# A change to a kernel

A Trainium2 kernel in Tile for eight cores. Each change is traced through the code before it is run; then its result is given, and at the end why.

## The inputs

From the reference program:

~~~python
kernel_name = 'mk_flamingo_gated_d1_seqx_r4_a84ed0'
~~~

The reference program's inputs, by name, type and shape, before any split over the cores:

~~~text
x: bfloat16 [1, 2048, 256]
ctx_768: bfloat16 [1, 1601, 192]
g_xattn: bfloat16 [1]
g_ffn: bfloat16 [1]
L0_xattn_Wq: bfloat16 [256, 256]
L0_xattn_bq: bfloat16 [256]
L0_xattn_Wk: bfloat16 [192, 256]
L0_xattn_bk: bfloat16 [256]
L0_xattn_Wv: bfloat16 [192, 256]
L0_xattn_bv: bfloat16 [256]
L0_xattn_W1: bfloat16 [256, 512]
L0_xattn_b1: bfloat16 [512]
L0_xattn_W2: bfloat16 [512, 256]
L0_xattn_b2: bfloat16 [256]
L0_ffn_Wg: bfloat16 [256, 16]
L0_ffn_bg: bfloat16 [16]
L0_ffn_w1: bfloat16 [16, 256, 256]
L0_ffn_b1: bfloat16 [16, 1]
L0_ffn_w2: bfloat16 [16, 256, 256]
L0_ffn_b2: bfloat16 [16, 1]
L0_ffn_w3: bfloat16 [16, 256, 256]
L0_ffn_b3: bfloat16 [16, 1]
~~~

## The kernel

This version passes the check below. Parts that the changes do not touch are left out, as marked.

~~~python
import concourse.tile as tile
from concourse import mybir
from concourse.kernels.custom_comms.mesh import tile_mesh_allgather_device
F32 = mybir.dt.float32
BF16 = mybir.dt.bfloat16
I32 = mybir.dt.int32
ALU = mybir.AluOpType
ACT = mybir.ActivationFunctionType
AX = mybir.AxisListType
GROUPS = [list(range(8))]
NTOK = 256
NKEY = 1601
# ... lines 13 to 15 left out
CAP = 64
R = 24
C = 32
# ... lines 19 to 21 left out
class CountingPE:
    def __init__(self, pe):
        self.pe, self.cols = pe, 0.0
    def matmul(self, out, lhsT, rhs, **kw):
        n = 1
        for d in rhs.shape[1:]:
            n *= d
        self.cols += n * lhsT.shape[0] / 128
        return self.pe.matmul(out, lhsT=lhsT, rhs=rhs, **kw)
    def transpose(self, out, in_, ident):
        self.cols += in_.shape[0] * in_.shape[0] / 128
        return self.pe.transpose(out, in_, ident)
def input_shard_spec():
    return {"x": (None, ("core_a", "core_b", "hbm"), None)}
def robust(tc, nc, ins, out, P, Q):
    V, S, G, T = nc.vector, nc.scalar, nc.gpsimd, nc.tensor
    C = 64
    with (
        tc.sbuf_pool(name="r_const", bufs=1) as cp,
        tc.sbuf_pool(name="r_work", bufs=1) as wp,
        tc.sbuf_pool(name="r_rot", bufs=3) as rp,
        tc.psum_pool(name="r_ps", bufs=2) as pp,
    ):
# ... lines 45 to 61 left out
        nc.sync.dma_start(out=wv_b[64:65], in_=ins[P + "bv"].unsqueeze(0))
# ... lines 63 to 68 left out
        G.memset(w1p[:], 0.0)
# ... lines 70 to 77 left out
        nc.sync.dma_start(out=b2r[:], in_=ins[P + "b2"].unsqueeze(0))
# ... lines 79 to 81 left out
        bgv = ins[Q + "bg"].unsqueeze(1)
# ... lines 83 to 92 left out
        for n in ("w1", "w2", "w3"):
# ... lines 94 to 99 left out
            we.append(w)
        idf = cp.tile([128, 128], F32, name="r_idf")
        G.memset(idf[:], 0.0)
        G.affine_select(out=idf[:], in_=idf[:], compare_op=ALU.not_equal, fill=1.0, base=0,
                        pattern=[[-1, 128]], channel_multiplier=1)
        idb = cp.tile([128, 128], BF16, name="r_idb")
        V.tensor_copy(idb[:], idf[:])
        pi = cp.tile([128, 1], I32, name="r_pi")
        G.iota(pi[:], pattern=[[0, 1]], base=0, channel_multiplier=1)
        par_i = cp.tile([128, 2], I32, name="r_par_i")
        V.tensor_scalar(out=par_i[:, 1:2], in0=pi[:], scalar1=4, scalar2=1,
                        op0=ALU.logical_shift_right, op1=ALU.bitwise_and)
        par = cp.tile([128, 2], F32, name="r_par")
        V.tensor_copy(par[:, 1:2], par_i[:, 1:2])
        V.tensor_scalar(out=par[:, 0:1], in0=par[:, 1:2], scalar1=-1.0, scalar2=1.0, op0=ALU.mult, op1=ALU.add)
        low = cp.tile([128, 2], F32, name="r_low")
        G.memset(low[:], 0.0)
        G.memset(low[0:64, 0:1], 1.0)
        G.memset(low[64:128, 1:2], 1.0)
        smask = cp.tile([128, 8, 8], F32, name="r_smask")
        G.memset(smask[:], 1.0)
        G.affine_select(out=smask[:], in_=smask[:], compare_op=ALU.is_ge, fill=0.0, base=0,
                        pattern=[[-16, 8], [0, 8]], channel_multiplier=1)
        G.affine_select(out=smask[:], in_=smask[:], compare_op=ALU.is_ge, fill=0.0, base=15,
                        pattern=[[16, 8], [0, 8]], channel_multiplier=-1)
        e16 = cp.tile([128, 16], F32, name="r_e16")
        V.tensor_reduce(out=e16[:], in_=idf[:].rearrange("p (s e) -> p e s", e=16), axis=AX.X, op=ALU.add)
        esum = cp.tile([128, 8, 16], BF16, name="r_esum")
        V.tensor_copy(esum[:], e16[:].unsqueeze(1).to_broadcast([128, 8, 16]))
        iot = cp.tile([128, 64], F32, name="r_iot")
        G.iota(iot[:], pattern=[[1, 64]], base=0, channel_multiplier=0, allow_small_or_imprecise_dtypes=True)
# ... lines 131 to 133 left out
        G.memset(on256[:], 1.0)
# ... lines 135 to 137 left out
        S.activation(tg[:], gx_b[:], ACT.Tanh)
# ... lines 139 to 147 left out
        V.tensor_copy(wg[:], wg_b[:].unsqueeze(2).to_broadcast([128, 2, 8, 16]))
        ebr = cp.tile([1, 2, 16, 64], BF16, name="r_ebr")
        V.tensor_copy(ebr[:], eb[:].unsqueeze(3).to_broadcast([1, 2, 16, 64]))
        def ln_stats(src, name):
# ... lines 152 to 157 left out
            S.activation(rs[:], mv[:, :, 1], ACT.Ln, bias=epsc[:])
            S.activation(rs[:], rs[:], ACT.Exp, scale=-0.5)
# ... lines 160 to 162 left out
        for t in range(2):
            V.tensor_scalar(out=xn[:, t, :], in0=x_sb[:, t, :], scalar1=mv1[:, t, 0:1], scalar2=rs1[:, t : t + 1],
                            op0=ALU.subtract, op1=ALU.mult)
# ... lines 166 to 173 left out
        for j in range(2):
# ... lines 175 to 177 left out
            for b in range(2):
                V.tensor_scalar(out=qbd[:, j, b, :], in0=qp[:, j, :], scalar1=bq[:, j : j + 1],
                                scalar2=par[:, b : b + 1], op0=ALU.add, op1=ALU.mult)
        ctA = wp.tile([128, KT * 128], BF16, name="r_ctA")
        ctB = wp.tile([65, KT * 128], BF16, name="r_ctB")
        G.memset(ctB[64:65, :], 1.0)
        kT = wp.tile([128, 2, KT * 128], BF16, name="r_kT")
        vA = wp.tile([128, KT, NH, 32], BF16, name="r_vA")
        G.memset(vA[:, :, :, 16:32], 1.0)
        for c in range(4):
# ... lines 188 to 196 left out
            S.copy(ctB[0:64, k0 * 128 : k0 * 128 + n], tA[0:64, 1, 0:n])
# ... lines 198 to 211 left out
        G.memset(onk[:], 1.0)
# ... lines 213 to 216 left out
        for t in range(2):
            for h in range(NH):
                j, a, b = h // 8, h % 8 // 2, h % 2
                for c in range(4):
# ... lines 221 to 224 left out
                    V.tensor_reduce(out=mx[:, t, h, c : c + 1], in_=mp[:, 0:n], axis=AX.X, op=ALU.max)
            with nc.allow_low_precision("a maximum in bf16"):
                V.tensor_reduce(out=mxr[:, t, :], in_=mx[:, t], axis=AX.X, op=ALU.max)
# ... lines 228 to 238 left out
        def scores(us):
# ... lines 240 to 249 left out
            pt = rp.tile([128, 3, 512], BF16, name="r_pt")
            S.activation(pt[0:kn, 0 : len(us)], sc[0:kn, 0 : len(us)], ACT.Exp, scale=0.25)
# ... lines 252 to 280 left out
        for m in range(4):
# ... lines 282 to 284 left out
            V.tensor_scalar(out=hT[:, m, :], in0=hp[:, m, :], scalar1=b1c[:, m : m + 1], scalar2=0.0,
                            op0=ALU.add, op1=ALU.max)
        x1 = wp.tile([128, 2, 256], F32, name="r_x1")
        yp = pp.tile([128, 2, 256], F32, tag="r_sm", name="r_yp")
        for t in range(2):
# ... lines 290 to 293 left out
            V.scalar_tensor_tensor(out=x1[:, t, :], in0=yp[:, t, :], scalar=tg[:, 0:1], in1=x_sb[:, t, :],
                                   op0=ALU.mult, op1=ALU.add)
        mv2, rs2 = ln_stats(x1, "ln2")
        xf = wp.tile([128, 2, 256], F32, name="r_xf")
        xb = wp.tile([128, 2, 256], BF16, name="r_xb")
        for t in range(2):
            V.tensor_scalar(out=xf[:, t, :], in0=x1[:, t, :], scalar1=mv2[:, t, 0:1], scalar2=rs2[:, t : t + 1],
                            op0=ALU.subtract, op1=ALU.mult)
        V.tensor_copy(xb[:], xf[:])
        xfT = wp.tile([128, 2, 256], F32, name="r_xfT")
        tpf = pp.tile([128, 2, 256], F32, tag="r_sm", name="r_tpf")
        for d in range(2):
            for t in range(2):
                T.transpose(tpf[:, d, t * 128 : t * 128 + 128], xf[:, t, d * 128 : d * 128 + 128], idf[:])
# ... lines 308 to 313 left out
        V.tensor_scalar(out=lg[:], in0=lp[:], scalar1=bgc[:], scalar2=None, op0=ALU.add)
        send = wp.tile([128, 72], F32, name="r_send")
        cur = lg
        for r in range(8):
            V.max(out=send[:, 8 * r : 8 * r + 8], in_=cur[:])
            if r < 7:
                nxt = rp.tile([128, 256], F32, name="r_mr")
# ... lines 321 to 324 left out
        V.tensor_scalar(out=nmx[:], in0=send[:, 0:1], scalar1=-1.0, scalar2=None, op0=ALU.mult)
        V.memset(send[:, 64:72], 0.0)
        junk = wp.tile([128, 256], F32, name="r_junk")
        S.activation(junk[:], lg[:], ACT.Exp, bias=nmx[:], accum_out=send[:, 64:65])
        recv = wp.tile([128, 8, 72], F32, name="r_recv")
        tile_mesh_allgather_device(tc, recv[:], send[:], "R p f -> S p R f", replica_groups=GROUPS)
        gm = wp.tile([128, 1], F32, name="r_gm")
        V.tensor_reduce(out=gm[:], in_=recv[:, :, 0], axis=AX.X, op=ALU.max)
        ngm = wp.tile([128, 1], F32, name="r_ngm")
        V.tensor_scalar(out=ngm[:], in0=gm[:], scalar1=-1.0, scalar2=None, op0=ALU.mult)
        w8 = wp.tile([128, 8], F32, name="r_w8")
        S.activation(w8[:], recv[:, :, 0], ACT.Exp, bias=ngm[:])
        V.tensor_tensor(out=w8[:], in0=w8[:], in1=recv[:, :, 64], op=ALU.mult)
        den = wp.tile([128, 1], F32, name="r_den")
        V.tensor_reduce(out=den[:], in_=w8[:], axis=AX.X, op=ALU.add)
        V.reciprocal(den[:], den[:])
        pr = wp.tile([128, 256], F32, name="r_pr")
        S.activation(pr[:], lg[:], ACT.Exp, bias=ngm[:])
        V.tensor_scalar(out=pr[:], in0=pr[:], scalar1=den[:], scalar2=None, op0=ALU.mult)
        own3 = wp.tile([128, 8, 8], F32, name="r_own3")
        V.tensor_tensor(out=own3[:], in0=send[:, 0:64].rearrange("p (s j) -> p s j", j=8), in1=smask[:], op=ALU.mult)
        own = wp.tile([128, 8], F32, name="r_own")
        V.tensor_reduce(out=own[:], in_=own3[:].rearrange("p s j -> p j s"), axis=AX.X, op=ALU.add)
        cnt = wp.tile([128, 8], F32, name="r_cnt")
        for j in range(8):
            cj = rp.tile([128, 8, 64], F32, name="r_cj")
            V.tensor_scalar(out=cj[:], in0=recv[:, :, 0:64], scalar1=own[:, j : j + 1], scalar2=0.0,
                            op0=ALU.is_gt, op1=ALU.add, accum_out=cnt[:, j : j + 1])
        selc = wp.tile([128, 8], F32, name="r_selc")
        sel1 = wp.tile([128, 1], F32, name="r_sel1")
        V.tensor_scalar(out=selc[:], in0=cnt[:], scalar1=float(CAP), scalar2=0.0, op0=ALU.is_lt, op1=ALU.add,
                        accum_out=sel1[:])
# ... lines 357 to 361 left out
        V.tensor_scalar(out=nm1[:], in0=np_[:, 0:1], scalar1=-1.0, scalar2=None, op0=ALU.add)
        oh = wp.tile([128, 64], F32, name="r_oh")
        thr = wp.tile([128, 1], F32, name="r_thr")
        V.tensor_scalar(out=oh[:], in0=iot[:], scalar1=nm1[:], scalar2=None, op0=ALU.is_equal)
        V.tensor_tensor(out=oh[:], in0=oh[:], in1=send[:, 0:64], op=ALU.mult)
        V.tensor_reduce(out=thr[:], in_=oh[:], axis=AX.X, op=ALU.add)
        has = wp.tile([128, 1], F32, name="r_has")
        V.tensor_scalar(out=has[:], in0=nm1[:], scalar1=0.0, scalar2=None, op0=ALU.is_ge)
        msk = wp.tile([128, 256], F32, name="r_msk")
        V.tensor_scalar(out=msk[:], in0=lg[:], scalar1=thr[:], scalar2=has[:], op0=ALU.is_ge, op1=ALU.mult)
        cum = wp.tile([128, 256], F32, name="r_cum")
        V.tensor_tensor_scan(out=cum[:], data0=on256[:], data1=msk[:], initial=0.0, op0=ALU.mult, op1=ALU.add)
        slot = wp.tile([128, 256], F32, name="r_slot")
        V.tensor_tensor(out=slot[:], in0=cum[:], in1=msk[:], op=ALU.mult)
        tps = pp.tile([128, 2, 2, 16], F32, tag="r_sm", name="r_tps")
        for t in range(2):
            T.transpose(tps[:, 0, t, :], slot[0:16, t * 128 : t * 128 + 128], idf[0:16, 0:16])
            T.transpose(tps[:, 1, t, :], pr[0:16, t * 128 : t * 128 + 128], idf[0:16, 0:16])
        sp = wp.tile([128, 2, 2, 16], F32, name="r_sp")
        V.tensor_copy(sp[:], tps[:])
        prb = wp.tile([128, 2, 16], BF16, name="r_prb")
        V.tensor_copy(prb[:], tps[:, 1])
        io1 = cp.tile([128, 64], F32, name="r_io1")
        V.tensor_scalar(out=io1[:], in0=iot[:], scalar1=1.0, scalar2=None, op0=ALU.add)
        Sb = wp.tile([128, 2, 16, 64], BF16, name="r_Sb")
        for t in range(2):
            V.tensor_tensor(out=Sb[:, t], in0=io1[:].unsqueeze(1).to_broadcast([128, 16, 64]),
                            in1=sp[:, 0, t, :].unsqueeze(2).to_broadcast([128, 16, 64]), op=ALU.is_equal)
        xs = wp.tile([128, 2, 1024], BF16, name="r_xs")
        h1 = wp.tile([128, 2, 1024], BF16, name="r_h1")
        h2 = wp.tile([128, 2, 1024], BF16, name="r_h2")
# ... lines 393 to 396 left out
        for i in range(8):
            for t in range(2):
                T.matmul(vps[:, i, :], lhsT=Sb[:, t, 2 * i : 2 * i + 2, :].rearrange("p e s -> p (e s)"),
                         rhs=prb[:, t, 2 * i : 2 * i + 2], start=(t == 0), stop=(t == 1), skip_group_check=True)
        vt = wp.tile([128, 8], F32, name="r_vt")
        V.tensor_scalar(out=vt[:], in0=vps[:, :, 0], scalar1=low[:, 0:1], scalar2=None, op0=ALU.mult)
        V.scalar_tensor_tensor(out=vs[:], in0=vps[:, :, 1], scalar=low[:, 1:2], in1=vt[:], op0=ALU.mult, op1=ALU.add)
        for c in range(2):
            cs = slice(512 * c, 512 * c + 512)
            gp = pp.tile([128, 2, 512], F32, tag="r_big", name="r_gp")
            for d in range(2):
                for t in range(2):
                    T.matmul(gp[:, d, :], lhsT=xb[:, t, d * 128 : d * 128 + 128],
                             rhs=Sb[:, t, 8 * c : 8 * c + 8, :].rearrange("p e s -> p (e s)"),
                             start=(t == 0), stop=(t == 1))
            V.tensor_copy(xs[:, :, cs], gp[:])
            src = xs
            for l, dst in ((0, h1), (1, h2)):
# ... lines 415 to 425 left out
                S.activation(dst[:, :, cs], lp_[:], ACT.Relu)
                src = dst
            y3 = pp.tile([128, 4, 256], F32, tag="r_big", name="r_y3")
            for e in range(8):
                for k in range(2):
                    T.matmul(y3[64 * (e % 2) : 64 * (e % 2) + 64, e // 2, :],
                             lhsT=h2[:, k, 512 * c + 64 * e : 512 * c + 64 * e + 64],
                             rhs=we[2][:, 8 * c + e, k, :], start=(k == 0), stop=(k == 1), skip_group_check=True)
            for i in range(4):
                I = 4 * c + i
                V.tensor_scalar(out=yS[:, I, :], in0=y3[:, i, :], scalar1=b3c[:, I : I + 1], scalar2=vs[:, I : I + 1],
                                op0=ALU.add, op1=ALU.mult)
            stp = pp.tile([128, 4, 256], BF16, tag="r_sm", name="r_stp")
            for i in range(4):
                for t in range(2):
                    T.transpose(stp[:, i, t * 128 : t * 128 + 128],
                                Sb[:, t, 8 * c + 2 * i : 8 * c + 2 * i + 2, :].rearrange("p e s -> p (e s)"), idb[:])
            S.copy(ST[:, 4 * c : 4 * c + 4, :], stp[:])
        op = pp.tile([128, 2, 256], F32, tag="r_sm", name="r_op")
        res = wp.tile([128, 2, 256], BF16, name="r_res")
        for t in range(2):
# ... lines 447 to 449 left out
            V.scalar_tensor_tensor(out=res[:, t, :], in0=op[:, t, :], scalar=tg[:, 1:2], in1=x1[:, t, :],
                                   op0=ALU.mult, op1=ALU.add)
        every = wp.tile([128, 8, 512], BF16, name="r_every")
        tile_mesh_allgather_device(tc, every[:], res[:].rearrange("p t d -> p (t d)"), "R p f -> S p R f", replica_groups=GROUPS)
# ... lines 454 to 467 left out
def fast(tc, nc, ins, out, P, Q, flag):
    V, S, G, T = nc.vector, nc.scalar, nc.gpsimd, CountingPE(nc.tensor)
    S.preload_act_table_set("natural_log_exp_and_others")
    with (
        tc.sbuf_pool(name="const", bufs=1) as cp,
        tc.sbuf_pool(name="work", bufs=1) as wp,
        tc.sbuf_pool(name="rot", bufs=3) as rp,
        tc.manual_schedule(),
    ):
# ... lines 477 to 487 left out
        load_ctx(S, 0, 2)
        nc.sync.dma_start(out=wk[:], in_=ins[P + "Wk"].rearrange("(k p) d -> p k d", p=96))
        S.dma_start(out=wq[:], in_=ins[P + "Wq"].rearrange("(k p) d -> p k d", p=128))
        nc.sync.dma_start(out=bqr[0:1], in_=ins[P + "bq"].unsqueeze(0))
# ... lines 492 to 496 left out
        G.memset(idb[:], 0.0)
        G.affine_select(out=idb[:], in_=idb[:], compare_op=ALU.not_equal, fill=1.0, base=0,
                        pattern=[[-1, 128]], channel_multiplier=1)
        pi = cp.tile([128, 1], I32, name="pi")
        G.iota(pi[:], pattern=[[0, 1]], base=0, channel_multiplier=1)
# ... lines 502 to 507 left out
        G.memset(vA[:, :, :, 16:17], 1.0)
# ... lines 509 to 518 left out
        nc.sync.dma_start(out=b1r[:], in_=ins[P + "b1"].unsqueeze(0))
# ... lines 520 to 522 left out
        nc.sync.dma_start(out=b2r[:], in_=ins[P + "b2"].unsqueeze(0))
# ... lines 524 to 537 left out
        idf = cp.tile([128, 128], F32, name="idf")
        G.tensor_copy(idf[:], idb[:])
        tri = cp.tile([128, 128], BF16, name="tri")
        G.affine_select(out=tri[:], in_=onb[:, 0:128], compare_op=ALU.is_ge, fill=0.0, base=0,
                        pattern=[[1, 128]], channel_multiplier=-1)
        def blockmask(name, n, w):
            t = cp.tile([128, n], F32, name=name)
            G.memset(t[:], 1.0)
            G.affine_select(out=t[:], in_=t[:], compare_op=ALU.is_ge, fill=0.0, base=0,
                            pattern=[[-w, n]], channel_multiplier=1)
            G.affine_select(out=t[:], in_=t[:], compare_op=ALU.is_ge, fill=0.0, base=w - 1,
# ... lines 549 to 553 left out
        G.memset(blk[:], 0.0)
        for j in range(2):
            G.tensor_copy(blk[:, j, 8 * j : 8 * j + 8], smask[:])
        iot = cp.tile([128, 25], F32, name="iot")
        G.iota(iot[:], pattern=[[1, 25]], base=0, channel_multiplier=0, allow_small_or_imprecise_dtypes=True)
        io1 = cp.tile([128, C], BF16, name="io1")
        G.iota(io1[:], pattern=[[1, C]], base=1, channel_multiplier=0, allow_small_or_imprecise_dtypes=True)
        send = wp.tile([128, 28], F32, name="send")
        G.memset(send[:], 0.0)
        G.memset(send[:, 0:1], 3.0e38)
# ... lines 564 to 568 left out
        G.memset(b1g[:], 0.0)
        G.memset(b2g[:], 0.0)
# ... lines 571 to 573 left out
        ebr = cp.tile([128, 2, 2, 8, C], BF16, name="ebr")
        G.memset(ebr[:], 0.0)
# ... lines 576 to 581 left out
        xb = wp.tile([128, 2, 256], BF16, name="xb")
        lgr = wp.tile([128, 2, 8, 16], F32, name="lgr")
        lgt = lgr[:, :, 0, :]
        lg = wp.tile([128, 2, 24 + 128], F32, name="lg")
        recv = wp.tile([128, 8, 28], F32, name="recv")
        nmx = wp.tile([128, 1], F32, name="nmx")
        class LN:
# ... lines 589 to 598 left out
            def rstd_a(self):
                S.activation(self.rs[:], self.mv[:, 1:2], ACT.Ln, bias=epsc[:])
            def rstd_b(self):
                S.activation(self.rs[:], self.rs[:], ACT.Exp, scale=-0.5)
            def apply(self, dst, src):
                V.tensor_scalar(out=dst, in0=src, scalar1=self.mv[:, 0:1], scalar2=self.rs[:],
                                op0=ALU.subtract, op1=ALU.mult)
        with tc.psum_pool(name="ps", bufs=2) as pp:
            def sm(shape, dt, name):
                return pp.tile(shape, dt, tag="sm", name=name)
            class QHalf:
# ... lines 610 to 622 left out
                def proj(self, j):
# ... lines 624 to 629 left out
                    V.tensor_tensor(out=qbd[:, t, j], in0=qp[:].unsqueeze(1).to_broadcast([128, 2, 128]),
                                    in1=par[:].unsqueeze(2).to_broadcast([128, 2, 128]), op=ALU.mult)
            def warm(dst, n, start=True):
                w = dst.shape[-1]
                while n >= 64:
                    c = int(min(w, n))
                    T.matmul(dst[:, 0:c], lhsT=onb[:, 0:128], rhs=onb[:, 0:c], start=start, stop=True,
                             skip_group_check=True)
                    n -= c
            class KV:
# ... lines 640 to 643 left out
                def trans(self, part=None, act=False):
# ... lines 645 to 660 left out
                    if act:
                        S.copy(ctT[:, :, self.cs], tA[:, :, 0:n])
                    else:
                        V.tensor_copy(ctT[:, :, self.cs], tA[:, :, 0:n])
                def key(self, j, act=False):
# ... lines 666 to 669 left out
                    if act:
                        S.copy(kT[:, j, self.cs], kp[:, 0 : self.n])
# ... lines 672 to 685 left out
            def scores(n, hf, us):
# ... lines 687 to 689 left out
                for h in range(2):
                    for i, (kp, j, a) in enumerate(us):
                        k, jj = (2 * kp + h, j) if kp < 6 else (12, h)
                        T.matmul(sc[0:kn, i, 2 * h : 2 * h + 2, :],
                                 lhsT=kT[32 * a : 32 * a + 32, jj, k * 128 : k * 128 + kn],
                                 rhs=qbd[32 * a : 32 * a + 32, hf, jj], start=True, stop=True, skip_group_check=True)
                pt = rp.tile([128, w, 4, 128], BF16, name=f"pt{w}")
                S.activation(pt[0:kn, 0 : len(us)], sc[0:kn, 0 : len(us)], ACT.Exp, scale=0.25)
                avq.append((hf, us, pt, kn))
            def av():
                hf, us, pt, kn = avq.pop(0)
                first = False
                for i, (kp, j, a) in enumerate(us):
                    for h in range(2):
                        k, jj = (2 * kp + h, j) if kp < 6 else (12, h)
                        if hf not in accs:
                            full = pp.tile([128, 512], F32, tag="acc", name="acc", bufs=1)
                            accs[hf] = full[:, 0 : NH * 17].rearrange("p (h d) -> p h d", d=17)
                            spare[hf] = full[:, NH * 17 : 512]
                            first = True
                        for b in range(2):
                            hd = 8 * jj + 2 * a + b
                            T.matmul(accs[hf][:, hd, :], lhsT=pt[0:kn, i, 2 * h + b, :], rhs=vA[0:kn, k, hd, :],
                                     start=first, stop=False, skip_group_check=True)
                            first = False
            class Tail:
                def __init__(self, t):
                    self.t = t
                    self.ln = LN(f"ln2{t}")
                    self.rcp = rp.tile([128, NH, 1], F32, name="rcp")
                    self.at = rp.tile([128, NH, 16], BF16, name="at")
                    self.aT = rp.tile([128, 2, 128], BF16, name="aT")
                    self.hT = rp.tile([128, 4, 128], BF16, name="hT")
                    self.x1T = rp.tile([128, 2, 128], F32, name="x1T")
                def norm(self):
                    acc = accs[self.t]
                    V.reciprocal(self.rcp[:], acc[:, :, 16:17])
                    V.tensor_tensor(out=self.at[:], in0=acc[:, :, 0:16], in1=self.rcp[:].to_broadcast([128, NH, 16]),
# ... lines 728 to 733 left out
                def hidden(self, h, act):
# ... lines 735 to 742 left out
                    if act:
                        S.activation(self.hT[:, 2 * h : 2 * h + 2, :], hp[:], ACT.Relu)
# ... lines 745 to 768 left out
                def out_dim(self, d, act):
# ... lines 770 to 778 left out
                    if d == 1:
                        if act:
                            S.copy(self.x1T[:], yT[:])
# ... lines 782 to 785 left out
                def logits(self):
# ... lines 787 to 789 left out
                    V.tensor_scalar(out=lgr[:, self.t], in0=lp[:].unsqueeze(1).to_broadcast([128, 8, 16]),
                                    scalar1=self.ln.rs[:], scalar2=None, op0=ALU.mult)
                def spread(self):
                    lr = sm([128, 128], F32, "lr")
                    T.transpose(lr[:], lgr[:, self.t].rearrange("p s e -> p (s e)"), idf[:])
                    V.tensor_copy(lg[:, self.t, 24:152], lr[:])
                def sort(self, r):
# ... lines 797 to 801 left out
                    if r < 2:
                        n_ = self.cur.shape[-1]
                        nxt = rp.tile([128, 152], F32, name="mr")
# ... lines 805 to 807 left out
                def lnx(self):
                    self.ln.apply(xb[:, self.t, :], x1[:, self.t, :])
            def gate_a():
                V.tensor_scalar(out=ge[:], in0=gx_b[:], scalar1=2.0, scalar2=80.0, op0=ALU.mult, op1=ALU.min)
            def gate_b():
                S.activation(ge[:], ge[:], ACT.Exp)
            def gate_c():
                V.tensor_scalar(out=ge[:], in0=ge[:], scalar1=1.0, scalar2=None, op0=ALU.add)
                V.reciprocal(ge[:], ge[:])
                V.tensor_scalar(out=tg[:], in0=ge[:], scalar1=-2.0, scalar2=1.0, op0=ALU.mult, op1=ALU.add)
# ... lines 818 to 820 left out
            def setup_b1():
# ... lines 822 to 824 left out
                V.tensor_tensor(out=b1g[0:1], in0=bp[:], in1=b1r[:], op=ALU.add)
            def setup_wg():
# ... lines 827 to 830 left out
                V.scalar_tensor_tensor(out=wgc[:], in0=wgm[:].unsqueeze(1).to_broadcast([128, 2, 16]),
                                       scalar=-1.0 / 256, in1=wg[:], op0=ALU.mult, op1=ALU.add)
            def setup_small():
                with nc.allow_low_precision("0 and 1"):
                    V.tensor_reduce(out=esum[:], in_=idb[:].rearrange("p (s e) -> p e s", e=16), axis=AX.X, op=ALU.add)
                V.tensor_tensor(out=b3t[:], in0=eb3[:].rearrange("p (i e) -> p i e", e=4),
                                in1=vm[:].unsqueeze(1).to_broadcast([128, 4, 4]), op=ALU.mult)
                V.tensor_reduce(out=b3c[:], in_=b3t[:], axis=AX.X, op=ALU.add)
                for h in range(2):
                    for l in range(2):
                        hh = h if l == 0 else 1 - h
                        V.tensor_copy(ebr[0:1, h, l], eb[:, l, 8 * hh : 8 * hh + 8].unsqueeze(2).to_broadcast([1, 8, C]))
# ... lines 843 to 847 left out
            def squares():
                for j in range(2):
                    G.tensor_tensor(out=sqk[:, j, :], in0=kT[:, j, 0:NKEY], in1=kT[:, j, 0:NKEY], op=ALU.mult)
                G.tensor_tensor(out=sqq[:], in0=qbd[:], in1=qbd[:], op=ALU.mult)
            def norm_k(c):
                n = min(512, NKEY - 512 * c)
                np_ = sm([16, 512], F32, "nkp")
                for j in range(2):
                    T.matmul(np_[:, 0:n], lhsT=blk[:, j, :], rhs=sqk[:, j, 512 * c : 512 * c + n],
                             start=(j == 0), stop=(j == 1))
                V.tensor_reduce(out=nk[:, c : c + 1], in_=np_[:, 0:n], axis=AX.X, op=ALU.max)
            def norm_q():
                np_ = sm([16, 2, 256], F32, "nqp")
                for t in range(2):
                    for j in range(2):
                        T.matmul(np_[:, t, :], lhsT=blk[:, j, :], rhs=sqq[:, t, j], start=(j == 0), stop=(j == 1),
                                 skip_group_check=True)
                V.tensor_reduce(out=nq1[:], in_=np_[:], axis=AX.XY, op=ALU.max)
            def norm_flag():
                V.tensor_reduce(out=nk1[:], in_=nk[:], axis=AX.X, op=ALU.max)
                V.tensor_tensor(out=nk1[:], in0=nk1[:], in1=nq1[:], op=ALU.mult)
                V.tensor_scalar(out=nk1[:], in0=nk1[:], scalar1=LIM2, scalar2=None, op0=ALU.is_le)
                V.tensor_scalar(out=send[0:16, 26:27], in0=nk1[:], scalar1=-1.0, scalar2=1.0, op0=ALU.mult, op1=ALU.add)
            q0, q1 = QHalf(0), QHalf(1)
            kv = [KV(c) for c in range(4)]
            q0.stats()
            V.tensor_scalar(out=par_i[:, 1:2], in0=pi[:], scalar1=4, scalar2=1,
                            op0=ALU.logical_shift_right, op1=ALU.bitwise_and)
            V.tensor_copy(par[:, 1:2], par_i[:, 1:2])
            V.tensor_scalar(out=par[:, 0:1], in0=par[:, 1:2], scalar1=-1.0, scalar2=1.0, op0=ALU.mult, op1=ALU.add)
            wm0 = pp.tile([128, 3, 512], F32, tag="sc3", name="wm0", bufs=1)
            warm(wm0[:, 0, :], 2560)
            q0.ln.rstd()
            q0.apply()
            kv[0].trans(act=True)
            warm(wm0[:, 0, 0:128], 256)
            q0.trans()
            warm(wm0[:, 0, 0:128], 256)
            kv[0].key(0, act=True)
            q0.proj(0)
            kv[1].trans()
            full = [(kp, j, a) for kp in range(6) for j in range(2) for a in range(4)]
            short = [(6, 0, a) for a in range(4)]
            seq = []
            for hf, parts in ((0, (full, short)), (1, (short[0:2], full, short[2:4]))):
                for part in parts:
                    i = 0
                    while i < len(part):
                        w = 3 if len(seq) % 2 == 0 else 2
                        seq.append((hf, part[i : i + w]))
                        i += w
            t0, t1 = Tail(0), Tail(1)
            bg0 = {
                1: [lambda: kv[1].key(0)], 2: [lambda: kv[1].key(1)], 3: [lambda: val(0, 1), q1.stats],
                4: [lambda: kv[2].trans(0)], 5: [lambda: val(2, 3), q1.ln.rstd_a], 6: [lambda: kv[2].trans(1)],
                7: [lambda: kv[2].key(0), q1.ln.rstd_b], 8: [lambda: val(4)], 9: [lambda: kv[2].key(1), q1.apply],
                10: [lambda: val(5), lambda: kv[3].trans(0)], 11: [lambda: val(6, 7), gate_a],
                12: [lambda: kv[3].trans(1)], 13: [lambda: kv[3].key(0), gate_b], 14: [lambda: val(8)],
                15: [lambda: val(9), lambda: kv[3].key(1)], 16: [q1.trans, gate_c],
                17: [lambda: val(10), lambda: q1.proj(0)], 18: [lambda: val(11), lambda: q1.proj(1)],
                19: [lambda: val(12), setup_w2], 20: [squares],
            }
            bg1 = {
                0: [setup_wg], 1: [t0.norm], 2: [setup_b1], 3: [t0.trans], 4: [lambda: t0.hidden(0, False)],
                5: [lambda: t0.hidden(1, False)], 6: [lambda: t0.out_tok(0)], 7: [lambda: t0.out_tok(1)],
                8: [lambda: t0.out_dim(0, False), t0.keep], 10: [lambda: t0.out_dim(1, False)], 9: [setup_small],
                11: [t0.ln.rstd_a], 12: [t0.ln.rstd_b, lambda: norm_k(0)], 13: [t0.logits], 14: [lambda: norm_k(1)],
                15: [t0.spread], 16: [lambda: norm_k(2), lambda: t0.sort(0)], 17: [lambda: t0.sort(1)],
                18: [lambda: norm_k(3), lambda: t0.sort(2)], 19: [norm_q, t0.lnx], 20: [norm_flag],
            }
            n0 = sum(1 for hf, _ in seq if hf == 0)
            want = T.cols
            for n, (hf, us) in enumerate(seq):
                scores(n, hf, us)
                if n == 0:
                    q0.proj(1)
                    kv[0].key(1)
                local = n if hf == 0 else n - n0
                if hf == 0:
                    lag = 5 if n < 15 else 4 if n < 18 else 3
                else:
                    lag = 2 if local < 2 or local > 17 else 3
                    if local == 20:
                        lag = 1
                while len(avq) > lag:
                    av()
                for f in (bg0 if hf == 0 else bg1).get(local, ()):
# ... lines 935 to 943 stand in the diff
                        wm = sm([128, 512], F32, "wm")
                        warm(wm, want - T.cols)
            assert local >= max(bg1), local
            while avq:
                av()
            wmt = pp.tile([128, 3, 512], F32, tag="sc3", name="wmt", bufs=1)
            yy = pp.tile([128, 2, 512], F32, tag="sc2", name="yy", bufs=1)
            t1.yp = yy[:, 0, 0:256]
            t1.norm()
            t1.out_tok_x()
            warm(wmt[:, 0, :], 768)
            t1.trans()
            t1.yT = pp.tile([128, 2, 128], F32, tag="acc", name="yT1", bufs=1)
            t1.out_dim_x()
            warm(wmt[:, 0, :], 256)
            t1.hidden(0, False)
            t1.hidden(1, True)
            warm(wmt[:, 0, :], 128)
            t1.out_tok(0)
            t1.out_tok(1)
            t1.ln.rstd_a()
            t1.out_dim(0, True)
            t1.out_dim(1, True)
            t1.ln.rstd_b()
            warm(wmt[:, 0, :], 512)
            t1.logits()
            warm(wmt[:, 0, :], 256)
            t1.spread()
            warm(wmt[:, 0, :], 512 * 7)
            t1.sort(0)
            V.tensor_scalar(out=nmx[:], in0=send[:, 1:2], scalar1=-1.0, scalar2=None, op0=ALU.mult)
            junk = rp.tile([128, 2, 128], F32, name="junk")
            S.activation(junk[:], lg[:, :, 24:152], ACT.Exp, bias=nmx[:], accum_out=send[:, 25:26])
            t1.sort(1)
            t1.sort(2)
            own3 = wp.tile([128, 3, 8], F32, name="own3")
            own = wp.tile([128, 3], F32, name="own")
            with tc.collective(replica_groups=GROUPS, shared_outs=[recv[:]], sems=1) as cc:
                cc.remote_dma_broadcast_einops(recv[:], send[:], remote_sem=cc.sems[0], repeat="R p f -> S p R f")
                V.tensor_tensor(out=own3[:], in0=send[:, 1:25].rearrange("p (j s) -> p j s", s=8),
                                in1=smask[:].unsqueeze(1).to_broadcast([128, 3, 8]), op=ALU.mult)
                V.tensor_reduce(out=own[:], in_=own3[:], axis=AX.X, op=ALU.add)
                t1.keep()
                t1.lnx()
                cc.wait_inc(cc.sems[0], 16, acquire=[recv[:]])
        with tc.psum_pool(name="px", bufs=8, reuse_waits="tile") as px:
            def bank(shape, dt, name):
                return px.tile(shape, dt, tag="b", name=name)
            cnt = wp.tile([128, 3], F32, name="cnt")
            selc = wp.tile([128, 3], F32, name="selc")
            selb = wp.tile([128, 1], BF16, name="selb")
            oh = wp.tile([16, 25], F32, name="oh")
            thr = wp.tile([16, 1], F32, name="thr")
            mk = wp.tile([128, 2, 16], BF16, name="mk")
            rk = wp.tile([128, 2, 16], BF16, name="rk")
            Sb = wp.tile([128, 2, 16, C], BF16, name="Sb")
            gm = wp.tile([16, 1], F32, name="gm")
            ngm = wp.tile([16, 1], F32, name="ngm")
            w8 = wp.tile([16, 8], F32, name="w8")
            w8j = wp.tile([16, 8], F32, name="w8j")
            den = wp.tile([16, 1], F32, name="den")
            lden = wp.tile([16, 1], F32, name="lden")
            cc_ = wp.tile([16, 1], F32, name="cc_")
            pa = wp.tile([128, 2, 16], F32, name="pa")
            prb = wp.tile([128, 2, 16], BF16, name="prb")
            xs = wp.tile([128, 2, 512], BF16, name="xs")
            h1 = wp.tile([128, 2, 512], BF16, name="h1")
            h2 = wp.tile([128, 2, 512], BF16, name="h2")
            ST = wp.tile([128, 4, 256], BF16, name="ST")
            yS = wp.tile([128, 4, 256], BF16, name="yS")
            vt = wp.tile([128, 4, 4], F32, name="vt")
            vs = wp.tile([128, 4], F32, name="vs")
            b3v = wp.tile([128, 4], F32, name="b3v")
            l24s = wp.tile([128, 8], F32, name="l24s")
            l24 = wp.tile([128, 1], F32, name="l24")
            cnt4 = wp.tile([128, 1], F32, name="cnt4")
            fl1 = wp.tile([128, 1], F32, name="fl1")
            flb = wp.tile([128, 1], BF16, name="flb")
            res = [wp.tile([128, 256], BF16, name=f"res{t}") for t in range(2)]
            every = [wp.tile([128, 8, 256], BF16, name=f"every{t}") for t in range(2)]
            lps = {}
            def bias(h):
                for m in range(2):
                    b = bank([128, 2, 256], F32, "lps")
                    T.matmul(b[:], lhsT=onb[:, 0:128], rhs=ebr[:, h].rearrange("p l e s -> p l (e s)"),
                             start=True, stop=False, skip_group_check=True)
# ... lines 1030 to 1043 stand in the diff
            def layer(l, h, src, dst):
                cs = slice(256 * h, 256 * h + 256)
                for m in range(2):
                    for e in range(8):
                        for k in range(2):
                            T.matmul(lps[l, h, m][:, C * e : C * e + C],
                                     lhsT=we[l][:, 8 * h + e, k, m * 128 : m * 128 + 128],
                                     rhs=src[:, k, 256 * h + C * e : 256 * h + C * e + C],
                                     start=False, stop=(k == 1), skip_group_check=True)
                    if m == 0:
                        S.activation(dst[:, m, cs], lps[l, h, m][:], ACT.Relu)
                    else:
                        V.tensor_scalar(out=dst[:, m, cs], in0=lps[l, h, m][:], scalar1=0.0, scalar2=None, op0=ALU.max)
            def back(h):
                stp = bank([128, 2, 256], BF16, "stp")
                for i in range(2):
                    for t in range(2):
                        I = 2 * h + i
                        T.transpose(stp[:, i, t * 128 : t * 128 + 128],
                                    Sb[:, t, 4 * I : 4 * I + 4, :].rearrange("p e s -> p (e s)"), idb[:])
                V.tensor_copy(ST[:, 2 * h : 2 * h + 2, :], stp[:])
            def last(h):
                for i in range(2):
                    y3 = bank([128, 256], F32, "y3")
                    I = 2 * h + i
                    for k in range(2):
                        for e in range(4):
                            T.matmul(y3[32 * e : 32 * e + 32, :],
                                     lhsT=h2[:, k, 128 * I + C * e : 128 * I + C * e + C],
                                     rhs=we[2][:, 4 * I + e, k, :], start=(k == 0), stop=(k == 1),
                                     skip_group_check=True)
                    if i == 0:
                        V.tensor_scalar(out=yS[:, I, :], in0=y3[:], scalar1=b3c[:, I : I + 1],
                                        scalar2=vs[:, I : I + 1], op0=ALU.add, op1=ALU.mult)
                    else:
                        S.activation(yS[:, I, :], y3[:], ACT.Identity, scale=vs[:, I : I + 1], bias=b3v[:, I : I + 1])
            bias(0)
            bias(1)
            wmx = bank([128, 512], F32, "wmx")
            warm(wmx, 512 * 5)
            for j in range(3):
                cj = rp.tile([128, 8, 24], F32, name="cj")
                V.tensor_scalar(out=cj[:], in0=recv[:, :, 1:25], scalar1=own[:, j : j + 1], scalar2=0.0,
                                op0=ALU.is_gt, op1=ALU.add, accum_out=cnt[:, j : j + 1])
            V.tensor_scalar(out=selc[:], in0=cnt[:], scalar1=float(CAP), scalar2=0.0, op0=ALU.is_lt, op1=ALU.add,
                            accum_out=selb[:])
# ... lines 1090 to 1095 stand in the diff
            T.transpose(tb[:], thr[:].to_broadcast([16, 128]), idf[0:16, 0:16])
            warm(wmx, 512)
            V.tensor_tensor(out=mk[:], in0=lgt, in1=tb[:].unsqueeze(1).to_broadcast([128, 2, 16]), op=ALU.is_ge)
# ... lines 1099 to 1137 stand in the diff
                    T.matmul(vps[:, i, :], lhsT=Sb[:, t, 4 * i : 4 * i + 4, :].rearrange("p e s -> p (e s)"),
                             rhs=prb[:, t, 4 * i : 4 * i + 4], start=(t == 0), stop=(t == 1), skip_group_check=True)
# ... lines 1140 to 1145 stand in the diff
            last(1)
            for t in range(2):
                op = bank([128, 256], F32, "op")
                for i in range(4):
                    T.matmul(op[:], lhsT=ST[:, i, t * 128 : t * 128 + 128], rhs=yS[:, i, :],
                             start=(i == 0), stop=(i == 3), skip_group_check=True)
                V.scalar_tensor_tensor(out=res[t][:], in0=op[:], scalar=tg[:, 1:2], in1=x1[:, t, :],
                                       op0=ALU.mult, op1=ALU.add)
            V.tensor_scalar(out=flag[:], in0=flp[:], scalar1=0.0, scalar2=None, op0=ALU.is_gt)
            with tc.collective(replica_groups=GROUPS, shared_outs=[e[:] for e in every], sems=2) as cc:
                for t in range(2):
                    cc.remote_dma_broadcast_einops(every[t][:], res[t][:], remote_sem=cc.sems[t], repeat="R p f -> S p R f")
                for t in range(2):
                    cc.wait_inc(cc.sems[t], 16, acquire=[every[t][:]])
            ov = out[0].rearrange("(r t p) d -> p r t d", r=8, p=128)
            for t in range(2):
                nc.sync.dma_start(out=ov[:, :, t, :], in_=every[t][:])
~~~

## The check

Each version is built for the chip and then run in the instruction-level simulator with its race detector on. The run must end, and the outputs must be finite and agree with the reference within bounds. A version can fail by a data race, a semaphore race, a deadlock, NaN or inf, wrong values, a read of memory that it has not written, or a refusal by the build. The simulator fills memory that was never written with NaN and refuses most reads of bytes that still belong to an earlier tile. Tile gives a tile its slot at its first write; tiles of one tag take their slots in the order in which the code first writes them, while other ready work may be reordered; a deadlock over slots is found when the kernel is built.

## Change 1, to the kernel above

~~~diff
--- before.py
+++ after.py
@@ -935,9 +935,7 @@
                     f()
                 want = max(want + (1331 if n % 2 == 0 else 904) * (1.5 if n < 6 else 1.3),
                            T.cols - 200)
-                if hf == 1 and local == 20:
-                    pass
-                elif T.cols < want - (0 if n % 2 == 1 or n < 6 else 256):
+                if T.cols < want - (0 if n % 2 == 1 or n < 6 else 256):
                     if hf in spare:
                         warm(spare[hf], want - T.cols, start=False)
                     else:
@@ -1030,14 +1028,15 @@
                     lps[0, h, m], lps[1, 1 - h, m] = b[:, 0, :], b[:, 1, :]
             def onehot(h):
                 for t in range(2):
-                    V.tensor_tensor(out=Sb[:, t, 8 * h : 8 * h + 8], in0=io1[:].unsqueeze(1).to_broadcast([128, 8, C]),
+                    (V if h == 0 else G).tensor_tensor(out=Sb[:, t, 8 * h : 8 * h + 8], in0=io1[:].unsqueeze(1).to_broadcast([128, 8, C]),
                                     in1=rk[:, t, 8 * h : 8 * h + 8].unsqueeze(2).to_broadcast([128, 8, C]),
                                     op=ALU.is_equal)
             def gather(h):
-                gp = bank([128, 2, 256], F32, "gp")
+                gp = []
                 for d in range(2):
+                    gp.append(bank([128, 256], F32, "gp"))
                     for t in range(2):
-                        T.matmul(gp[:, d, :], lhsT=xb[:, t, d * 128 : d * 128 + 128],
+                        T.matmul(gp[d][:], lhsT=xb[:, t, d * 128 : d * 128 + 128],
                                  rhs=Sb[:, t, 8 * h : 8 * h + 8, :].rearrange("p e s -> p (e s)"),
                                  start=(t == 0), stop=(t == 1), skip_group_check=True)
                 return gp
@@ -1090,6 +1089,9 @@
             np_ = bank([16, 1], F32, "np_")
             T.matmul(np_[:], lhsT=esum[:], rhs=selb[:], start=True, stop=True)
             warm(wmx, 512)
+            V.tensor_reduce(out=gm[:], in_=recv[0:16, :, 1], axis=AX.X, op=ALU.max)
+            V.tensor_scalar(out=ngm[:], in0=gm[:], scalar1=-1.0, scalar2=None, op0=ALU.mult)
+            S.activation(w8[:], recv[0:16, :, 1], ACT.Exp, bias=ngm[:])
             V.scalar_tensor_tensor(out=oh[:], in0=iot[0:16], scalar=np_[:, 0:1], in1=send[0:16, 0:25],
                                    op0=ALU.is_equal, op1=ALU.mult, accum_out=thr[:])
             tb = bank([128, 16], F32, "tb")
@@ -1099,39 +1101,29 @@
             rkp = bank([128, 2, 16], F32, "rkp")
             T.matmul(rkp[:], lhsT=tri[:], rhs=mk[:], start=True, stop=False, skip_group_check=True)
             T.matmul(rkp[:, 1, :], lhsT=onb[:, 0:128], rhs=mk[:, 0, :], start=False, stop=True, skip_group_check=True)
-            warm(wmx, 1024)
+            warm(wmx, 512)
+            V.tensor_tensor(out=w8j[:], in0=w8[:], in1=recv[0:16, :, 25], op=ALU.mult)
+            V.tensor_reduce(out=den[:], in_=w8j[:], axis=AX.X, op=ALU.add)
+            S.activation(lden[:], den[:], ACT.Ln)
             V.tensor_tensor(out=rk[:], in0=rkp[:], in1=mk[:], op=ALU.mult)
             onehot(0)
+            onehot(1)
             gp = gather(0)
-            S.copy(xs[:, :, 0:256], gp[:])
-            onehot(1)
+            S.copy(xs[:, 0, 0:256], gp[0][:])
+            V.tensor_copy(xs[:, 1, 0:256], gp[1][:])
+            V.tensor_tensor(out=cc_[:], in0=ngm[:], in1=lden[:], op=ALU.subtract)
             gp = gather(1)
-            S.copy(xs[:, 0, 256:512], gp[:, 0, :])
-            V.tensor_copy(xs[:, 1, 256:512], gp[:, 1, :])
-            V.tensor_reduce(out=gm[:], in_=recv[0:16, :, 1], axis=AX.X, op=ALU.max)
-            V.tensor_scalar(out=ngm[:], in0=gm[:], scalar1=-1.0, scalar2=None, op0=ALU.mult)
+            S.copy(xs[:, 0, 256:512], gp[0][:])
+            V.tensor_copy(xs[:, 1, 256:512], gp[1][:])
+            cb = bank([128, 16], F32, "cb")
+            T.transpose(cb[:], cc_[:].to_broadcast([16, 128]), idf[0:16, 0:16])
             layer(0, 0, xs, h1)
-            S.activation(w8[:], recv[0:16, :, 1], ACT.Exp, bias=ngm[:])
+            V.tensor_tensor(out=pa[:], in0=lgt, in1=cb[:].unsqueeze(1).to_broadcast([128, 2, 16]), op=ALU.add)
+            S.activation(prb[:], pa[:], ACT.Exp)
             back(0)
-            V.tensor_tensor(out=w8j[:], in0=w8[:], in1=recv[0:16, :, 25], op=ALU.mult)
-            V.tensor_reduce(out=den[:], in_=w8j[:], axis=AX.X, op=ALU.add)
             V.tensor_tensor(out=l24s[:], in0=recv[:, :, 24], in1=smask[:], op=ALU.mult)
             V.tensor_reduce(out=l24[:], in_=l24s[:], axis=AX.X, op=ALU.add)
             layer(0, 1, xs, h1)
-            S.activation(lden[:], den[:], ACT.Ln)
-            back(1)
-            V.tensor_tensor(out=cc_[:], in0=ngm[:], in1=lden[:], op=ALU.subtract)
-            cj = rp.tile([128, 8, 24], F32, name="cj")
-            V.tensor_scalar(out=cj[:], in0=recv[:, :, 1:25], scalar1=l24[:], scalar2=0.0,
-                            op0=ALU.is_gt, op1=ALU.add, accum_out=cnt4[:])
-            V.tensor_reduce(out=fl1[:], in_=recv[:, :, 26], axis=AX.X, op=ALU.max)
-            layer(1, 0, h1, h2)
-            cb = bank([128, 16], F32, "cb")
-            T.transpose(cb[:], cc_[:].to_broadcast([16, 128]), idf[0:16, 0:16])
-            V.scalar_tensor_tensor(out=flb[:], in0=cnt4[:], scalar=float(CAP), in1=fl1[:], op0=ALU.is_lt, op1=ALU.add)
-            V.tensor_tensor(out=pa[:], in0=lgt, in1=cb[:].unsqueeze(1).to_broadcast([128, 2, 16]), op=ALU.add)
-            S.activation(prb[:], pa[:], ACT.Exp)
-            layer(1, 1, h1, h2)
             vps = bank([128, 4, 4], F32, "vps")
             for i in range(4):
                 for t in range(2):
@@ -1140,6 +1132,14 @@
             V.tensor_tensor(out=vt[:], in0=vps[:], in1=vm[:].unsqueeze(1).to_broadcast([128, 4, 4]), op=ALU.mult)
             V.tensor_reduce(out=vs[:], in_=vt[:], axis=AX.X, op=ALU.add)
             V.tensor_tensor(out=b3v[:], in0=vs[:], in1=b3c[:], op=ALU.mult)
+            layer(1, 0, h1, h2)
+            back(1)
+            cj = rp.tile([128, 8, 24], F32, name="cj")
+            V.tensor_scalar(out=cj[:], in0=recv[:, :, 1:25], scalar1=l24[:], scalar2=0.0,
+                            op0=ALU.is_gt, op1=ALU.add, accum_out=cnt4[:])
+            V.tensor_reduce(out=fl1[:], in_=recv[:, :, 26], axis=AX.X, op=ALU.max)
+            layer(1, 1, h1, h2)
+            V.scalar_tensor_tensor(out=flb[:], in0=cnt4[:], scalar=float(CAP), in1=fl1[:], op0=ALU.is_lt, op1=ALU.add)
             last(0)
             flp = bank([1, 1], F32, "flp")
             T.matmul(flp[:], lhsT=flb[:], rhs=onb[:, 0:1], start=True, stop=True)
~~~

### Trace

1. The diff, hunk by hunk.
   - Hunk 1 drops the `hf == 1 and local == 20: pass` arm, so the last score step may issue filler matmuls into `spare[1]` (the acc bank).
   - Hunk 2 sends `onehot(1)` to `G` and makes `gather` return two `[128, 256]` F32 tiles of tag "b" instead of one `[128, 2, 256]`.
   - Hunk 3 moves `gm`, `ngm`, `w8` up, before `oh`.
   - Hunk 4 halves one filler, moves `w8j`, `den`, `lden`, `cc_`, `cb`, `pa`, `prb` up, puts `onehot(1)` before `gather(0)`, splits the copies into `xs` between S and V, and has `vps` precede layer 1.
   - Hunk 5 moves `layer(1, 0)`, `back(1)`, `cj`, `cnt4`, `fl1`, `layer(1, 1)`, `flb` behind `b3v`.

2. Hunk 1: does `spare[1]` exist at local 20? `full` has 6·2·4 = 48 units and `short` 4. For hf 0, widths 3,2,… take 48 units in 19 steps; `short` then starts at n = 19 with width 2, then the remaining 2 units: 21 steps, n0 = 21. For hf 1, n = 21 takes two units, n = 22 to 40 take 48, n = 41 takes two. So local runs 0 to 20 and local 20 is the last trip, n = 41. The lag there is 1 and earlier at most 3, so `av()` has popped hf 1 entries well before and has set `spare[hf] = full[:, NH * 17 : 512]`. `hd` reaches 8+6+1 = 15, so 16 heads take 272 columns and the spare is 240 wide.

3. Could that filler spoil the head sums? It runs with `start=False`, so it clears no written-bit; the bank's only clear is the `first` matmul of `av`, and the filler names only columns 272 to 511. Its data is ones times ones, finite. The remaining entry of `avq` then adds to columns below 272. `t1.norm` reads `acc[:, :, 0:16]` and column 16 of each head, never the spare. The slot passes on only at `yT1`, later in program order. Amount: at most about 904·1.3 plus backlog, in pieces of at most 240. No fault here, only time.

4. Hunk 2, the engine. `G.tensor_tensor` reads `io1` and `rk` (both BF16 SBUF) and writes `Sb` (BF16 SBUF). The Trainium skill bars GpSimd from PSUM, and none of these is PSUM. `rk` comes from `V.tensor_tensor(out=rk[:], in0=rkp[:], …)`, which precedes it in the text, a cross-engine dependency Tile turns into a wait. Shapes are `[128, 8, 32]` three-dimensional. Is `is_equal` allowed there? The Trainium skill does not say; the kernel gives G `tensor_tensor` with mult and `affine_select` comparisons. It is an ordinary two-input elementwise op, and no printed line forbids it; a small residual remains.

5. Do the Pool cores race with one another? `onehot(1)` writes Sb[:, 0, 8:16] and Sb[:, 1, 8:16] in two instructions; the second reads neither output of the first. The next readers are T in `gather(1)` and `back(1)`, plus `vps`. They wait on G's completion. V's halves are elements 0:8, so no bytes overlap.

6. PSUM slots, eight of tag "b". `bias(0)` and `bias(1)` take four, alive until layer 1. Then `wmx`, `np_`, `tb`, `rkp` take the other four. `gather(0)` needs two: `np_` ends at `oh`, `tb` at `mk`, `rkp` at `rk`, `wmx` at the last `warm(wmx, 512)`, all earlier in the text than the first gather. The ninth tile therefore needs one of these four freed slots, as lps tiles are still pending. `gather(1)` takes the remaining two. Four banks now hold gp tiles.

7. Is there a slot cycle at `cb`? It is the thirteenth tile and needs a gp tile's release. The S queue runs `w8` exp, `lden`, copy gp0[0], copy gp1[0]; V runs `den`, `rk`, two `onehot(0)`, copy gp0[1], `cc_`, copy gp1[1]. `lden` waits on V's `den`, which is earlier on V; `cc_` waits on `lden`, which is ahead of both S copies. Both gathers precede `cb` on T. So every release waits only on earlier work. Then stp for `back(0)`, `vps`, stp for `back(1)`, two y3, `flp`, two y3, two op follow, each but `flp` (read last, with only four tiles behind it) with readers issued before the later claimants; lps tiles also free after layer 1. No cycle appears.

8. Compute cycle: T does `cb`, `layer(0, 0)`, `back(0)`, `layer(0, 1)`, `vps`. V does its relu for layer (0,0), then `pa`, then the ST copy; S does relu, then `prb`. `vps` needs `prb`, whose chain needs `cb` and, through the relus ahead of it, `layer(0, 0)`, both earlier than `vps` on T. V's `vt`, `vs`, `b3v` wait on `vps` and precede layer (1,0)'s V work; T's layer (1,0) needs `h1` only, already issued. Progress holds.

9. Moved reads, who writes first? `gm` reads recv column 1, released by `cc.wait_inc(cc.sems[0], 16, acquire=[recv[:]])` in the earlier collective. `ngm` follows `gm`, `w8` uses `ngm` as a `[16, 1]` bias, `w8j` multiplies by recv column 25, which holds the `accum_out=send[:, 25:26]` sums. `den`, `lden`, `cc_`, `cb`, `pa`, `prb` come in dependency order. `own` and `smask` users are unmoved. `l24` precedes `cj`, `cnt4` and `fl1` precede `flb`, and `flb` precedes `flp`. Values are unchanged by the order.

10. The accumulate bits in the lps banks: `bias` uses `start=True` once over both halves `b[:, 0, :]` and `b[:, 1, :]`, and `layer` uses `start=False`. The Trainium skill's PSUM page says a first matmul clears the whole 2 KiB bank; could a moved `vps` or `cb` clear a partial sum? They are separate tiles, each padded to one bank, and lps tiles are live, so they never share. The gp split also ends the two-groups-in-a-bank case.

11. Bank conflicts: layer (1,0) writes bias(1)'s banks, whose other half layer (0,1) reads through S and V. Tile orders same-bank pairs across engines. gp0[0] under S and gp0[1] under V are different banks. `vs` slicing: `vps` groups run one after another on disjoint columns with both t steps adjacent, so a later start cannot lose an open sum.

12. Consumers of the late pieces: `last(0)` reads h2 first half, `vs`, `b3v`, `b3c`; all are written above it. The `op` matmuls read ST (both `back` calls done) and yS. `cj` is the fourth tile of a three-deep tag and reuses the first, whose only access is its V write, earlier on the same queue.

13. Weighing: no fault found. The riskiest new access is `onehot(1)` on G against T's read of `Sb[:, t, 8:16]` in `gather(1)`, closed by Tile's dependency on the tile and by operands all in SBUF; the next is the four gp slots, closed by the releases in step 7. The forecast is a pass, with the comparison on G as the remaining doubt.

Verdict before the run: it passes the check (chance of passing: 86 in 100).

### Result

The version was refused by the build.

~~~text
AssertionError: tensor_tensor on nc.gpsimd: is_equal with in0 dt.bfloat16, in1 dt.bfloat16 and out dt.bfloat16 has no Pool-engine datapath: with a floating-point out the Pool engine runs only pow, or add, subtract and mult on floating-point inputs (neuron-cc: NCC_IBIR766 "the Pool engine only supports pow/add/subtract/mult for float TensorTensor", or NCC_IXCG966 / NCC_IXCG083 when in0 is a 32- or 64-bit integer); use nc.vector.tensor_tensor
~~~

## Trying a fix

The build refuses "is_equal" on "nc.gpsimd" with in0, in1 and out all bfloat16: with a floating-point out, Pool runs only pow, or add, subtract and mult on floating-point inputs. The change wrote `(V if h == 0 else G).tensor_tensor(` in `onehot`, so `onehot(1)` sends `io1`, `rk` and `Sb`, all BF16, to G; `onehot(0)` stays on V. Step 4 met this operation but judged it allowed. A repair has to supply an engine that can compare: V, which ran this same instruction before the change and is the one the message names. Replacing the comparison by Pool arithmetic would take more instructions. The other printed `G.tensor_tensor` calls, in `squares`, use mult, and stay. The early `onehot(1)`, the split `gather` and the moved softmax chain remain.

~~~diff
--- before.py
+++ after.py
@@ -1029,5 +1029,5 @@
             def onehot(h):
                 for t in range(2):
-                    (V if h == 0 else G).tensor_tensor(out=Sb[:, t, 8 * h : 8 * h + 8], in0=io1[:].unsqueeze(1).to_broadcast([128, 8, C]),
+                    V.tensor_tensor(out=Sb[:, t, 8 * h : 8 * h + 8], in0=io1[:].unsqueeze(1).to_broadcast([128, 8, C]),
                                     in1=rk[:, t, 8 * h : 8 * h + 8].unsqueeze(2).to_broadcast([128, 8, C]),
                                     op=ALU.is_equal)
~~~

All four comparisons now run on V, so the refused Pool form is gone. V computes `onehot(1)` after `rk` and before the copies of `gather(0)`; it waits on nothing later, so no cycle arises. No tile or PSUM slot is added: four `lps` and four `gp` tiles fill the eight slots, and `cb` takes one that a copy releases. The remaining doubt is a second fault in the reordered chain that the refusal hid; a pass is likely. Chance of passing: 90 in 100.

The patched version passed the check.

The run confirms that the comparison was what the build refused, and that the rest of the change passes once the comparison is on V; the patched version was not run on a chip. The patch cures the fault. It gives up one part of the change, the second one-hot on Pool beside the first on V. The printed code shows no other place to mend. The hunks were run together, so none is proven alone.

## Why change 1 failed

The deciding rule comes from the build's message: on Pool, the dtype of the output narrows the list of ops that `tensor_tensor` may run, and a comparison into a floating-point tile is outside it. The operands all lie in SBUF, which satisfies a different rule. Before the change both one-hots were written as `V.tensor_tensor`, which kept the comparison off Pool.

On a chip. The build refuses this version, so no program exists and nothing reaches a chip.

The trace in hindsight. Step 4 went wrong. It reached the right instruction and asked the right question, but closed with "no printed line forbids it; a small residual remains", which takes the absence of a rule as permission. It also leaned on the comparisons of `affine_select`, a different instruction that says nothing of `tensor_tensor`.

The printed code gave a sign, though no proof: the printed `tensor_tensor` calls on Pool use `ALU.mult`, while an elementwise comparison of tensors such as the one that writes `mk` with `ALU.is_ge` is on `V`. Step 4 noted the BF16 operands but did not try the dtype against the op. The exact list of ops is given by the message.

Step 13's "no fault found" carries that error into the verdict. The slot count of step 6 holds, and so does step 12; the patched version passed with both parts unchanged.

To carry over. When a `tensor_tensor` is put on the Pool engine, check the op against the dtypes: by this message, a floating-point output on Pool allows only pow, or add, subtract and mult on floating-point inputs, so a comparison such as `is_equal` on bfloat16 tiles is refused.
